# A change to a kernel

A Trainium2 kernel in Tile. Each change is traced through the code before it is run; then its result is given, and at the end why.

## The inputs

The reference program's inputs, by name, type and shape:

~~~text
x: float32 [16, 64, 256]
ctx_1024: float32 [16, 1601, 256]
L0_xattn_Wq: float32 [256, 256]
L0_xattn_bq: float32 [256]
L0_xattn_Wk: float32 [256, 256]
L0_xattn_bk: float32 [256]
L0_xattn_Wv: float32 [256, 256]
L0_xattn_bv: float32 [256]
L0_xattn_Wo: float32 [256, 256]
L0_xattn_bo: float32 [256]
L0_attn_weight_q: float32 [256, 256]
L0_attn_weight_k: float32 [256, 256]
L0_attn_weight_v: float32 [256, 256]
L0_attn_theta: float32 [256]
L0_ffn_in_proj_w: float32 [768, 256]
L0_ffn_in_proj_b: float32 [768]
L0_ffn_out_proj_w: float32 [256, 256]
L0_ffn_out_proj_b: float32 [256]
L0_ffn_ln1_g: float32 [256]
L0_ffn_ln1_b: float32 [256]
L0_ffn_ln2_g: float32 [256]
L0_ffn_ln2_b: float32 [256]
L0_ffn_wg: float32 [256, 8]
L0_ffn_w1: float32 [8, 256, 1024]
L0_ffn_b1: float32 [8, 1024]
L0_ffn_w2: float32 [8, 1024, 256]
L0_ffn_b2: float32 [8, 256]
L1_xattn_norm_w: float32 [256]
L1_xattn_norm_b: float32 [256]
L1_xattn_norm1_w: float32 [256]
L1_xattn_norm1_b: float32 [256]
L1_xattn_Wq: float32 [256, 256]
L1_xattn_bq: float32 [256]
L1_xattn_Wk: float32 [256, 256]
L1_xattn_bk: float32 [256]
L1_xattn_Wv: float32 [256, 256]
L1_xattn_bv: float32 [256]
L1_xattn_Wo: float32 [256, 256]
L1_xattn_bo: float32 [256]
L1_attn_input_weights: float32 [256, 256]
L1_attn_xis: float32 [256]
L1_attn_proj_matrix: float32 [256, 256]
L1_ffn_q_node_w: float32 [15, 256]
L1_ffn_q_node_b: float32 [15]
L1_ffn_q_w1: float32 [16, 256, 64]
L1_ffn_q_b1: float32 [16, 64]
L1_ffn_q_w2: float32 [16, 64, 256]
L1_ffn_q_b2: float32 [16, 256]
L1_ffn_k_node_w: float32 [15, 256]
L1_ffn_k_node_b: float32 [15]
L1_ffn_k_w1: float32 [16, 256, 64]
L1_ffn_k_b1: float32 [16, 64]
L1_ffn_k_w2: float32 [16, 64, 256]
L1_ffn_k_b2: float32 [16, 256]
L1_ffn_v_node_w: float32 [15, 256]
L1_ffn_v_node_b: float32 [15]
L1_ffn_v_w1: float32 [16, 256, 64]
L1_ffn_v_b1: float32 [16, 64]
L1_ffn_v_w2: float32 [16, 64, 256]
L1_ffn_v_b2: float32 [16, 256]
~~~

## The kernel

This version passes the check below. Parts that the changes do not touch are left out, as marked.

~~~python
import math
from contextlib import ExitStack
from itertools import islice
import concourse.bass as bass
import concourse.tile as tile
from concourse import mybir
from concourse._compat import with_exitstack
from concourse.masks import make_identity
F32 = mybir.dt.float32
I32 = mybir.dt.int32
AF = mybir.ActivationFunctionType
ALU = mybir.AluOpType
AX = mybir.AxisListType
PSUM = bass.MemoryType.PSUM
P = 128
D = 256
B = 16
NQ = 64
NT = B * NQ
NB = NT // P
S = 1601
NC = 13
TAIL = S - 12 * P
SCH = [(0, 512), (512, 512), (1024, 512), (1536, S - 1536)]
PARTS = [(0, 4, 4 * P), (4, 3, 3 * P), (7, 3, 3 * P), (10, 3, S - 10 * P)]
# ... lines 26 to 31 stand in the diff
EPS = 1e-5
GAMMA = 0.96875
TOP_K = 32
NE = 8
CAP = NT // NE
# ... lines 37 to 75 left out
):
    nc = tc.nc
    const = ctx.enter_context(tc.tile_pool(name="const", bufs=1))
    small = ctx.enter_context(tc.tile_pool(name="small", bufs=3))
    def load_square(pool, src, n, name):
        t = pool.tile([P, n, 2, D], F32, name=name, tag=name)
        nc.gpsimd.dma_start(
            out=t.rearrange("p n c o -> p (n c) o"),
            in_=src.rearrange("(m p) o -> p m o", p=P),
# ... lines 85 to 94 left out
    def col(name, i):
        at, n = COLS[name]
        assert i < n
        return cols[:, at + i : at + i + 1]
# ... lines 99 to 111 left out
    def evacuate(dst, src):
        turn[0] += 1
        if turn[0] % 2:
            nc.scalar.copy(dst, src)
        else:
            nc.vector.tensor_copy(dst, src)
    def moments(src, k0, n, scale=1.0, bias=eps):
        st = small.tile([P, NB, 6], F32, name="ln_st", tag="ln_st")
        mv = small.tile([P, NB, 2], F32, name="ln_mv", tag="ln_mv")
        for k in range(n):
            nc.vector.bn_stats(out=st[:, k, :], in_=src[:, k0 + k, :])
            nc.vector.bn_aggr(out=mv[:, k, :], in_=st[:, k, :])
        rstd = small.tile([P, NB], F32, name="ln_rstd", tag="ln_rstd")
        nc.scalar.activation(rstd[:, 0:n], mv[:, 0:n, 1], AF.Sqrt, bias=bias, scale=scale)
# ... lines 126 to 128 left out
    def layernorm(dst, src, scale=1.0, bias=eps, halves=HALVES, shared=False):
        for k0, n in halves:
            mv, rstd = moments(src, k0, n, scale, bias)
# ... lines 132 to 136 left out
            for k in range(n):
                if shared and k % 2:
                    nc.scalar.activation(
                        dst[:, k0 + k, :], src[:, k0 + k, :], AF.Identity,
                        bias=off[:, k : k + 1], scale=rstd[:, k : k + 1],
                    )
                    continue
                nc.vector.tensor_scalar(
                    dst[:, k0 + k, :], src[:, k0 + k, :], mv[:, k, 0:1], rstd[:, k : k + 1],
                    ALU.subtract, ALU.mult,
                )
    def transposed(src, pool, write, halves=(0, 1)):
        for half in halves:
            for c in range(2):
                ps = pool.tile([P, 512], F32, name="ps_t", tag="mm")
                for j in range(4):
                    nc.tensor.transpose(
                        ps[:, j * P : (j + 1) * P],
                        src[:, half * 4 + j, c * P : (c + 1) * P],
                        ident,
                    )
                write(c, half, ps)
    def to_cols(dst):
        def write(c, half, ps):
            evacuate(dst[:, c, half * 512 : (half + 1) * 512], ps)
        return write
    def project_T(pool, w, src, write, halves=(0, 1)):
        for half in halves:
            for oc in range(2):
                ps = pool.tile([P, 512], F32, name="ps_p", tag="mm")
                for dc in range(2):
                    nc.tensor.matmul(
                        ps,
                        lhsT=w[:, dc, oc * P : (oc + 1) * P],
                        rhs=src[:, dc, half * 512 : (half + 1) * 512],
# ... lines 172 to 174 left out
                write(oc, half, ps)
    def project(pool, w, src, write):
        for k in range(NB):
            ps = pool.tile([P, D], F32, name="ps_n", tag="mm")
            for dc in range(2):
                nc.tensor.matmul(
                    ps,
                    lhsT=src[:, dc, k * P : (k + 1) * P],
# ... lines 183 to 186 left out
            write(k, ps)
    def biased(dst, name):
        def write(oc, half, ps):
            nc.scalar.activation(
                dst[:, oc, half * 512 : (half + 1) * 512], ps, AF.Identity, bias=col(name, oc)
            )
        return write
# ... lines 194 to 202 left out
    with ExitStack() as ph:
        wp = ph.enter_context(tc.tile_pool(name="x0_w", bufs=1))
        act = ph.enter_context(tc.tile_pool(name="x0_act", bufs=1))
        memp = ph.enter_context(tc.tile_pool(name="x0_mem", bufs=6))
        work = ph.enter_context(tc.tile_pool(name="x0_work", bufs=2))
        ps_s = ph.enter_context(tc.tile_pool(name="x0_ps_s", bufs=1, space=PSUM))
        ps_m = ph.enter_context(tc.tile_pool(name="x0_ps_m", bufs=3, space=PSUM))
        ps_u = ph.enter_context(tc.tile_pool(name="x0_ps_u", bufs=1, space=PSUM))
# ... lines 211 to 213 left out
        def turned_pair(k, mems, memTs):
            for h in range(2):
                mems.append(load_mem(memp, 2 * k + h))
                memTs.append(work.tile([P, 2, S], F32, name="mT", tag="mT"))
            for n0, n in SCH:
                for h in range(2):
                    for dc in range(2):
                        pt = ps_m.tile([P, 512], F32, name="pt", tag="mm")
                        for j in range((n + P - 1) // P):
                            c = n0 // P + j
                            nc.tensor.transpose(
                                pt[:, j * P : j * P + chunk(c)],
# ... lines 226 to 228 left out
                        nc.scalar.copy(memTs[h][:, dc, n0 : n0 + n], pt[:, 0:n])
                        yield
        xnT = act.tile([P, 2, NT], F32, name="xnT", tag="b")
        qT = act.tile([P, 2, NT], F32, name="qT", tag="c")
# ... lines 233 to 235 left out
        def queries(half):
            xn = act.tile([P, NB // 2, D], F32, name="xn", tag=f"a{half}")
            k0, n = HALVES[half]
            mv, rstd = moments(X, k0, n)
            for k in range(n):
                latest[0] = nc.vector.tensor_scalar(
                    xn[:, k, :], X[:, k0 + k, :], mv[:, k, 0:1], rstd[:, k : k + 1],
                    ALU.subtract, ALU.mult,
                ).ins
            for c in range(2):
                pt = ps_m.tile([P, 512], F32, name="ps_t", tag="mm")
                for j in range(4):
                    nc.tensor.transpose(
                        pt[:, j * P : (j + 1) * P], xn[:, j, c * P : (c + 1) * P], ident
                    )
                to_cols(xnT)(c, half, pt)
            project_T(ps_m, wqT, xnT, biased(qT, "L0_xattn_bq"), (half,))
            qkT = act.tile([P, 2, NT // 2], F32, name="qkT", tag=f"a{half}")
            qkTs.append(qkT)
            project_T(ps_m, wk, qT, lambda oc, _, ps: evacuate(qkT[:, oc, :], ps), (half,))
            ps = ps_m.tile([P, NB // 2], F32, name="ps_b", tag="mm")
            for k in range(n):
                for oc in range(2):
                    nc.tensor.matmul(
                        ps[:, k : k + 1],
                        lhsT=qT[:, oc, (k0 + k) * P : (k0 + k + 1) * P],
                        rhs=col("L0_xattn_bk", oc),
# ... lines 263 to 269 left out
        for _ in turned_pair(0, first_mems, first_memTs):
# ... lines 271 to 291 left out
        def choose(sco):
# ... lines 293 to 295 left out
            nmax = small.tile([P, 1], F32, name="nmax", tag="nmax")
            for r in range(TOP_K // 8):
                t8 = top[:, r * 8 : (r + 1) * 8]
                src = sco if r == 0 else left
# ... lines 300 to 305 left out
            tot = small.tile([P, 1], F32, name="tot", tag="tot")
# ... lines 307 to 313 left out
        def gather(k, mems, pr, rtot):
            aT = work.tile([P, NC, P], F32, name="aT", tag="aT", bufs=1)
            for c0 in range(0, NC, 4):
                pt = ps_m.tile([P, 512], F32, name="pt", tag="mm")
# ... lines 318 to 344 left out
            pt = ps_m.tile([P, D], F32, name="pt2", tag="mm")
# ... lines 346 to 354 left out
        for k in range(NB + 2):
            last = gather(k - 2, *chosen.pop(k - 2)) if k >= 2 else iter(())
# ... lines 357 to 380 left out
    x1 = ctx.enter_context(ExitStack())
# ... lines 382 to 387 left out
    wq, wk, wv, wo = (w_x[:, i, :, :] for i in range(4))
# ... lines 389 to 396 left out
        for _ in range(3):
# ... lines 398 to 421 left out
    def turned_mem(mt, mT, pool):
        for part, dc in TURN_STEPS:
            c0, nch, n = PARTS[part]
            pt = pool.tile([P, 512], F32, name="pt", tag="mm")
# ... lines 426 to 432 left out
            nc.scalar.activation(
                mT[:, dc, c0 * P : c0 * P + n], pt[:, 0:n], AF.Identity,
                bias=col("L1_norm_b", dc), scale=col("L1_norm_w", dc),
# ... lines 436 to 439 left out
    def keys(mT, kT, pool):
        for part, oc in KEY_STEPS:
            c0, _, n = PARTS[part]
# ... lines 443 to 479 left out
            pool.tile([P, 2, S], F32, name="kT", tag="kT"),
# ... lines 481 to 486 left out
    def run(steps):
        for _ in steps:
            pass
    kvs_of[0] = x1.enter_context(tc.tile_pool(name="x1_kv0", bufs=1))
    with ExitStack() as ph:
        wp = ph.enter_context(tc.tile_pool(name="rt_w", bufs=1))
        act = ph.enter_context(tc.tile_pool(name="rt_act", bufs=1))
        ps_m = ph.enter_context(tc.tile_pool(name="rt_ps", bufs=6, space=PSUM))
# ... lines 495 to 507 left out
        pos = act.tile([P, NQ], F32, name="pos")
        nc.gpsimd.iota(
            pos, pattern=[[1, NQ]], base=1, channel_multiplier=0,
# ... lines 511 to 518 left out
        xn = act.tile([P, NB, D], F32, name="xn")
        layernorm(xn, X)
        xnT = act.tile([P, 2, NT], F32, name="xnT")
        transposed(xn, ps_m, to_cols(xnT))
        def turned(dst):
            def write(oc, half, ps):
# ... lines 525 to 531 left out
        qT = act.tile([P, 2, NT], F32, name="qT")
        kT = act.tile([P, 2, NT], F32, name="kT")
# ... lines 534 to 558 left out
    with ExitStack() as ph:
        wp = ph.enter_context(tc.tile_pool(name="ff_w", bufs=1))
        keep = ph.enter_context(tc.tile_pool(name="ff_keep", bufs=1))
        dram = ph.enter_context(
            tc.tile_pool(name="ff_dram", bufs=1, space=bass.MemoryType.DRAM)
        )
        ps_m = ph.enter_context(tc.tile_pool(name="ff_ps", bufs=2, space=PSUM))
# ... lines 566 to 581 left out
        with ExitStack() as sub:
            act = sub.enter_context(tc.tile_pool(name="mha_act", bufs=1))
            work = sub.enter_context(tc.tile_pool(name="mha_work", bufs=2))
# ... lines 585 to 604 left out
            qT = act.tile([P, 2, NT], F32, name="qT")
            kT = act.tile([P, 2, NT], F32, name="kT")
# ... lines 607 to 614 left out
            for gg in range(NB // 2):
                aTs = []
                for par, pool in ((0, ps_e), (1, ps_o)):
                    ps = pool.tile([P, 4, P], F32, name="ps_h", tag="sc")
                    for i in range(4):
                        t0 = (gg * 2 + i // 2) * P
                        lo = par * 64
                        nc.tensor.matmul(
                            ps[:, i, :],
                            lhsT=qT[lo : lo + 64, i % 2, t0 : t0 + P],
                            rhs=kT[lo : lo + 64, i % 2, t0 : t0 + P],
# ... lines 626 to 628 left out
                    sm = work.tile([P, 4, P], F32, name="sm", tag=f"sm{par}")
# ... lines 630 to 643 left out
                    pt = ps_m.tile([P, 4, P], F32, name="pt", tag="mm")
                    for i in range(4):
                        nc.tensor.transpose(pt[:, i, :], sm[:, i, :], ident)
                    aT = work.tile([P, 4, P], F32, name="aT", tag=f"aT{par}")
                    evacuate(aT, pt)
                    aTs.append(aT)
# ... lines 650 to 661 left out
                for oc in range(2):
                    evacuate(
                        oT[:, oc, :].rearrange("p (l n) -> p n l", n=NQ)[:, gg * 16 : (gg + 1) * 16, :],
                        po[:, oc, :, :].rearrange("p g (n l) -> p (g n) l", l=B),
# ... lines 666 to 670 left out
        def scaled(dst, src, g, then, halves=HALVES):
            for k0, n in halves:
                mv, rstd = moments(src, k0, n)
                for k in range(n):
                    nc.vector.scalar_tensor_tensor(
                        dst[:, k0 + k, :], src[:, k0 + k, :], mv[:, k, 0:1], row(g),
# ... lines 677 to 687 left out
        with ExitStack() as sub:
            act = sub.enter_context(tc.tile_pool(name="moe_act", bufs=1))
            work = sub.enter_context(tc.tile_pool(name="moe_work", bufs=2))
            ew = sub.enter_context(tc.tile_pool(name="moe_ew", bufs=2))
            ps_x = sub.enter_context(tc.tile_pool(name="moe_ps", bufs=4, space=PSUM))
# ... lines 693 to 702 left out
            nc.gpsimd.iota(
                spare, pattern=[[P, NB]], base=NT, channel_multiplier=1,
# ... lines 705 to 711 left out
            before = act.tile([P, P], F32, name="before")
            nc.gpsimd.memset(before, 1.0)
            nc.gpsimd.affine_select(
                out=before, in_=before, pattern=[[1, P]], compare_op=ALU.is_ge, fill=0.0,
                base=-1, channel_multiplier=-1,
            )
            y1T = act.tile([P, 2, NT], F32, name="y1T", tag="y1T")
# ... lines 719 to 742 left out
            nc.vector.tensor_tensor(cand, gates, gval.unsqueeze(2).to_broadcast(wide), ALU.is_equal)
# ... lines 744 to 746 left out
            mask = act.tile(wide, F32, name="mask")
            nc.vector.tensor_tensor(mask, first.unsqueeze(2).to_broadcast(wide), ranks, ALU.is_equal)
            ps = ps_x.tile([P, NB, NE], F32, name="ps_c", tag="mm")
            nc.tensor.matmul(ps, lhsT=before, rhs=mask, start=True, stop=False)
            for k in range(1, NB):
                nc.tensor.matmul(
                    ps[:, k:NB, :],
                    lhsT=ones,
                    rhs=mask[:, k - 1 : k, :].to_broadcast([P, NB - k, NE]),
# ... lines 756 to 758 left out
            nc.vector.tensor_tensor(cand, ps, mask, ALU.mult)
# ... lines 760 to 771 left out
            nc.vector.tensor_scalar(slot, slot, float(NT - 1), None, ALU.min)
# ... lines 773 to 776 left out
            for k in range(NB):
                sent.append(nc.gpsimd.indirect_dma_start(
# ... lines 779 to 796 left out
            dT = act.tile([P, 2, NT], F32, name="dT")
            transposed(dsp, ps_x, to_cols(dT))
            b1_at = COLS["moe_b1"][0]
            for e in range(NE):
                w1, w2, b2 = experts.pop(e) if e in experts else load_expert(e)
                hT = work.tile([P, 8, CAP], F32, name="hT", tag="hT")
                for g in range(2):
# ... lines 804 to 815 left out
                    nc.vector.tensor_tensor(
                        hT[:, g * 4 : (g + 1) * 4, :], ps,
# ... lines 818 to 820 left out
                for f in range(8):
                    nc.tensor.matmul(
                        ps, lhsT=hT[:, f, :], rhs=w2[:, f, :], start=(f == 0), stop=False
                    )
                nc.tensor.matmul(ps, lhsT=ones[0:1, :], rhs=b2, start=False, stop=True)
                ye = work.tile([P, D], F32, name="ye", tag="ye")
                nc.scalar.copy(ye, ps)
# ... lines 828 to 832 left out
            for half in HALVES:
                for k in range(half[0], half[0] + half[1]):
                    back = work.tile([P, D], F32, name="back", tag="back", bufs=4)
# ... lines 836 to 843 left out
    for b in range(2):
        run(fetch(b))
    for b in range(2):
        mTs[b] = new_mT()
        run(turned_mem(mems.pop(b), mTs[b], ps_early))
        if b == 0:
            kvs[0] = new_kv(0)
            mT = mTs.pop(0)
            run(keys(mT, kvs[0][0], ps_early))
            run(values(mT, kvs[0][1], ps_early, nc.scalar.copy))
            run(fetch(2))
    early.close()
    kvs_of[1] = x1.enter_context(tc.tile_pool(name="x1_kv1", bufs=1))
    dram = x1.enter_context(tc.tile_pool(name="x1_dram", bufs=1, space=bass.MemoryType.DRAM))
# ... lines 858 to 863 stand in the diff
    def load_fff(f, first, second):
        if first is not None:
            fw1[f] = first[:, 0:2048].rearrange("p (c h) -> p c h", c=2)
            nc.sync.dma_start(out=fw1[f], in_=fff_w1[f].rearrange("(c p) h -> p c h", p=P))
        if second is not None:
            fw2[f] = second[:, 0:2048].rearrange("p (m o) -> p m o", m=8)
            nc.sync.dma_start(out=fw2[f], in_=fff_w2[f].rearrange("(m p) o -> p m o", p=P))
    def fb2_home():
        return home["K0"][0:16, 2048 : 2048 + 3 * D].rearrange("p (f o) -> p f o", f=3)
    def first_homes():
        for name in "AC":
            t = memp.tile([P, NC, D], F32, name="memt", tag="memt")
            home[name] = t.rearrange("p c d -> p (c d)")
        home["M"] = new_mT().rearrange("p c s -> p (c s)")
        nc.sync.dma_start(
            out=home["A"][:, 2048:3072].rearrange("p (m o) -> p m o", o=D),
            in_=w_rf.rearrange("(m p) o -> p m o", p=P),
        )
        misc = home["C"][:, 3072:3328]
# ... lines 883 to 886 left out
        load_fff(0, home["A"], home["M"])
# ... lines 888 to 900 left out
    def misc_of(name):
        misc = home["C"][:, 3072:3328]
        if name == "nodes":
            return misc[:, 0:90].rearrange("p (c n) -> p c n", c=2)
# ... lines 905 to 910 stand in the diff
        return home["M"][:, 2048:3072] if i == 3 else home["V1"][:, 0:1024]
    def by_tokens(place):
        return place.rearrange("p (k d) -> p k d", d=D)
    def by_features(place):
        return place.rearrange("p (c t) -> p c t", c=2)
    def norm_steps(dst, src):
        st = small.tile([P, 4, 6], F32, name="c_st", tag="c_st", bufs=1)
        mv = small.tile([P, 4, 2], F32, name="c_mv", tag="c_mv", bufs=1)
# ... lines 919 to 925 stand in the diff
            nc.gpsimd.tensor_scalar(
                dst[:, k, :], src[:, k, :], off[:, k : k + 1], rs[:, k : k + 1],
# ... lines 928 to 936 stand in the diff
                nc.tensor.transpose(
# ... lines 938 to 944 stand in the diff
            for j in range(2):
                for dc in range(2):
                    nc.tensor.matmul(
                        ps[:, j, :],
                        lhsT=srcT[:, dc, (k + j) * P : (k + j + 1) * P],
                        rhs=w[:, dc, :],
                        start=(dc == 0),
# ... lines 952 to 958 stand in the diff
        b0, b1, b2, b3 = (block_of(i) for i in ((0, 1, 2, 3) if h == 0 else (1, 2, 3, 4)))
        wrf = home["A"][:, 2048:3072].rearrange("p (n c o) -> p n c o", n=2, c=2)
        iwT, gT = wrf[:, 0, :, :], wrf[:, 1, :, :]
        nab = home["A"][:, 3072:3328]
        wfT = spare_rows[:, 0:512].rearrange("p (c o) -> p c o", c=2)
        oh, on, onT = by_tokens(b0), by_tokens(b1), by_features(b2)
# ... lines 965 to 970 left out
        def rates(dst, src, sq, n):
            for rc in range(2):
                rcs = slice(rc * P, (rc + 1) * P)
                pf = ps_m.tile([P, 512], F32, name="pf", tag="mm")
                for dc in range(2):
                    nc.tensor.matmul(
                        pf[:, 0:n], lhsT=gT[:, dc, rcs], rhs=src[:, dc, :],
# ... lines 978 to 984 left out
                nc.scalar.activation(dst[:, rc, :], pf[:, 0:n], AF.Exp, bias=col("xis", rc))
                yield
        if h == 0:
            nc.gpsimd.tensor_tensor(
                gT, gT, row("xis").unsqueeze(1).to_broadcast([P, 2, D]), ALU.mult
            )
            nc.gpsimd.tensor_tensor(nab, row("xis"), row("xis"), ALU.mult)
            nc.gpsimd.tensor_scalar(nab, nab, -0.5, None, ALU.mult)
# ... lines 993 to 999 stand in the diff
        )
        nc.gpsimd.tensor_tensor(Xh, Xh, oh, ALU.add)
# ... lines 1002 to 1034 stand in the diff
            for dc in range(2):
                nc.tensor.matmul(
                    ps[:, k, :],
                    lhsT=xnT[:, dc, k * P : (k + 1) * P],
# ... lines 1039 to 1045 left out
        at = spare_rows[:, at0 + 180 : at0 + 360].rearrange("p (k n) -> p k n", n=NODES)
        cur = spare_rows[:, at0 + 360 : at0 + 372]
        bit = spare_rows[:, at0 + 372 : at0 + 384]
        nc.vector.tensor_tensor(
# ... lines 1050 to 1055 stand in the diff
        yield
        for _ in range(3):
            nc.vector.tensor_tensor(
                at, misc_of("node").unsqueeze(1).to_broadcast(wide),
                cur.unsqueeze(2).to_broadcast(wide), ALU.is_equal,
            )
            nc.vector.tensor_tensor(at, at, way, ALU.mult)
            nc.vector.reduce_sum(out=bit, in_=at, axis=AX.X)
            nc.vector.tensor_scalar(cur, cur, 2.0, 1.0, ALU.mult, ALU.add)
# ... lines 1065 to 1074 stand in the diff
        nc.vector.memset(even, 0.0)
        for j in range(4):
            nc.vector.memset(even[32 * j : 32 * j + 16, :], 0.25)
        odd = act.tile([P, 1], F32, name="odd")
# ... lines 1079 to 1081 left out
        for oc in range(2):
            for h in range(2):
                nc.vector.tensor_tensor(
                    hbias[:, oc, h : h + 1], col("L1_bq", oc), halves[h], ALU.mult
# ... lines 1086 to 1090 left out
        qnT = act.tile([P, 2, NT], F32, name="qnT", tag="a")
        def normed(dst, wname, bname):
            def write(c, half, ps):
                nc.scalar.activation(
                    dst[:, c, half * 512 : (half + 1) * 512], ps, AF.Identity,
                    bias=col(bname, c), scale=col(wname, c),
                )
            return write
        qh = act.tile([P, 2, B, 2, NQ], F32, name="qh", tag="qh")
        def head_pairs(oc, half, ps):
            for h in range(2):
                nc.scalar.activation(
                    qh[:, oc, half * 8 : (half + 1) * 8, h, :],
                    ps.rearrange("p (b q) -> p b q", q=NQ),
                    AF.Identity, bias=hbias[:, oc, h : h + 1], scale=halves[h],
# ... lines 1106 to 1117 left out
        def score(b, oc, part, kT):
            c0, nch, n = PARTS[part]
            scs = [ps_s.tile([P, 512], F32, name=f"sc{j}", tag=f"sc{j}") for j in range(4)]
            for j in range(4):
                rs = slice(32 * j, 32 * j + 32)
                nc.tensor.matmul(
                    scs[j][:, 0:n],
                    lhsT=qh[rs, oc, b, :, :],
                    rhs=kT[rs, oc, c0 * P : c0 * P + n],
# ... lines 1127 to 1130 left out
        def negmax(j, oc, part, sc, nmax):
            n = PARTS[part][2]
            nm = nmax[:, oc * 4 + j, part : part + 1]
            nc.vector.reduce_max(out=nm, in_=sc[:, 0:n], axis=AX.X, negate=True)
            return nm
        def exponent(j, oc, part, sc, nm, tot):
            n = PARTS[part][2]
            blk = oc * 4 + j
            aj = work.tile([P, 512], F32, name="a", tag=f"a{j}", bufs=2)
            nc.scalar.activation(
                aj[:, 0:n], sc[:, 0:n], AF.Exp, bias=nm, accum_out=tot[:, blk, part : part + 1]
            )
            return aj
        def turn_over(part, a, then):
            c0, nch, n = PARTS[part]
            aTs = []
            for c in range(nch):
                m = chunk(c0 + c)
                pt = ps_m.tile([P, 512], F32, name="pt", tag="mm")
                for j in range(4):
                    nc.tensor.transpose(
                        pt[0:m, j * P : (j + 1) * P], a[j][:, c * P : c * P + m], ident
                    )
                aT = work.tile([P, 512], F32, name="aT", tag="aT", bufs=5)
                if c == 1:
                    nc.scalar.copy(aT[0:m, :], pt[0:m, :])
                    then()
                else:
                    nc.vector.tensor_copy(aT[0:m, :], pt[0:m, :])
                aTs.append(aT)
            return aTs
        def weigh(oc, part, aTs, v, pos):
            c0, nch, n = PARTS[part]
            po = ps_m.tile([P, P], F32, name="po", tag="mm")
            for c in range(nch):
                m = chunk(c0 + c)
                for j in range(4):
                    blk = oc * 4 + j
                    nc.tensor.matmul(
                        po[32 * j : 32 * j + 32, :],
                        lhsT=v[0:m, c0 + c, blk * 32 : (blk + 1) * 32],
                        rhs=aTs[c][0:m, j * P : (j + 1) * P],
                        start=(c == 0),
# ... lines 1174 to 1180 stand in the diff
            nc.vector.tensor_reduce(out=low, in_=nmax, axis=AX.X, op=ALU.min)
            wt = small.tile(wide, F32, name="wt", tag="wt")
# ... lines 1183 to 1190 stand in the diff
            nc.vector.tensor_tensor(wt, wt, low.unsqueeze(2).to_broadcast(wide), ALU.mult)
            wtp = wt.rearrange("p g a -> p a g")
            for a0 in range(0, NPART, 2):
                pt = ps_m.tile([P, 512], F32, name="pt3", tag="mm")
                for i in range(4):
                    nc.tensor.transpose(
                        pt[:, i * P : (i + 1) * P], pos[:, a0 + i // 2, i % 2, :], ident
                    )
                view = pt.rearrange("p (a g h e) -> p a g h e", a=2, h=2, e=16)
                for h in range(2):
                    sl = slice(h * NQ, (h + 1) * NQ)
                    nc.vector.tensor_tensor(
                        parts[sl, a0 : a0 + 2, :, :], view[sl, :, :, h, :],
                        wtp[sl, a0 : a0 + 2, :].unsqueeze(3).to_broadcast([NQ, 2, 8, 16]),
                        ALU.mult,
# ... lines 1206 to 1212 stand in the diff
                sl = slice(h * NQ, (h + 1) * NQ)
                nc.gpsimd.tensor_tensor(
                    to[:, :, h, :], both[sl, 0, :, :], both[sl, 1, :, :], ALU.add
# ... lines 1216 to 1223 left out
        units = [(b, part, oc) for b in range(B) for part in range(NPART) for oc in range(2)]
        state = {}
        joining = made_k = made_v = turns = norms = late = iter(())
        a = None
        with tc.manual_schedule(engines=order):
            for u in range(len(units) + 1):
# ... lines 1230 to 1236 stand in the diff
                    if b + 1 < B:
                        kvs[b + 1] = new_kv(b + 1)
                        mT = mTs.pop(b + 1)
                        made_k = keys(mT, kvs[b + 1][0], ps_m)
                        made_v = values(mT, kvs[b + 1][1], ps_m, nc.vector.tensor_copy)
                    if b + 2 < B:
                        mTs[b + 2] = new_mT()
                        turns = turned_mem(mems.pop(b + 2), mTs[b + 2], ps_m)
                    if b + 3 < B:
                        norms = fetch(b + 3)
                    if b == B - 2:
                        first_homes()
                        late = after_attention(0)
                    if b == B - 1:
                        home["M2"] = new_mT().rearrange("p c s -> p (c s)")
                        load_fff(1, home["M2"], None)
                if now == (B - 1, 0, 1):
                    kT0, v0 = new_kv(0)
                    home["K0"] = kT0.rearrange("p c s -> p (c s)")
                    home["V0"] = v0.rearrange("p c d -> p (c d)")
                    load_fff(1, None, home["K0"])
                    load_fff(2, home["V0"], None)
                if now is not None:
                    b, part, oc = now
                    kT, _, _, nmax, tot = state[b]
                    scs = score(b, oc, part, kT)
                next(made_k, None)
                new, nms = [], []
                if now is not None:
                    for j in range(4):
                        nms.append(negmax(j, oc, part, scs[j], nmax))
                def weights(j):
                    if now is not None:
                        new.append(exponent(j, oc, part, scs[j], nms[j], tot))
                weights(0)
# ... lines 1272 to 1278 stand in the diff
                    weights(3)
                next(made_v, None)
                if u % 8 in (1, 2, 3):
                    next(joining, None)
                if u % 8 >= 3:
                    for _ in range(4):
                        next(norms, None)
# ... lines 1286 to 1308 stand in the diff
        home["K1"] = kT1.rearrange("p c s -> p (c s)")
        home["V1"] = v1.rearrange("p c d -> p (c d)")
        load_fff(2, None, home["K1"])
        nc.gpsimd.dma_start(
            out=fb2_home(), in_=fff_b2.rearrange("f l o -> l f o")
# ... lines 1314 to 1336 stand in the diff
                    nc.tensor.matmul(
                        ps,
                        lhsT=fw1[f][:, dc, m * P : (m + 1) * P],
                        rhs=xnT[:, dc, :],
# ... lines 1341 to 1354 stand in the diff
                    ocs = slice(oc * P, (oc + 1) * P)
                    ps = ps_f.tile([P, 512], F32, name="ps_o2", tag="mm")
                    for m in range(8):
                        nc.tensor.matmul(
                            ps, lhsT=fw2[f][:, m, ocs], rhs=hT[:, m, :], start=(m == 0), stop=False
                        )
                        if m % 3 == 2:
                            yield
                    nc.tensor.matmul(ps, lhsT=fb2[:, f, ocs], rhs=sel, start=False, stop=True)
                    evacuate((qT if f == 0 else kT)[:, oc, hs], ps)
                    yield
            else:
                for j in range(4):
                    ps = ps_f.tile([P, D], F32, name="ps_v", tag="mm")
                    for m in range(8):
                        nc.tensor.matmul(
                            ps, lhsT=hT[:, m, j * P : (j + 1) * P], rhs=fw2[f][:, m, :],
                            start=(m == 0), stop=False,
                        )
                        if m == 3:
                            yield
                    nc.tensor.matmul(
                        ps, lhsT=sel[:, j * P : (j + 1) * P], rhs=fb2[:, f, :],
                        start=False, stop=True,
                    )
                    evacuate(v[:, h * 4 + j, :], ps)
                    yield
        def attended(h):
            k0 = h * 4
            probs = home["K1"][:, 2048:2560].rearrange("p (k t) -> p k t", t=P)
            aT = home["K1"][:, 2560:3072].rearrange("p (k t) -> p k t", t=P)
            sm = home["V1"][:, 3072:3328].rearrange("p (k t) -> p k t", t=NQ)
            ps = ps_f.tile([P, 4, NQ], F32, name="ps_s", tag="mm")
            for j in range(4):
                for hh in range(2):
                    t0 = (k0 + j) * P + hh * NQ
                    for oc in range(2):
                        nc.tensor.matmul(
                            ps[hh * NQ : (hh + 1) * NQ, j, :],
                            lhsT=qT[:, oc, t0 : t0 + NQ],
                            rhs=kT[:, oc, t0 : t0 + NQ],
                            start=(oc == 0),
                            stop=(oc == 1),
                        )
            mx = small.tile([P, 4], F32, name="mx4", tag="mx4")
            nc.vector.reduce_max(out=mx, in_=ps, axis=AX.X)
            nc.vector.tensor_tensor(
                sm, ps, mx.unsqueeze(2).to_broadcast([P, 4, NQ]), ALU.subtract
            )
            yield
            for hh in range(2):
                hs = slice(hh * NQ, (hh + 1) * NQ)
                nc.scalar.activation(probs[hs, :, hs], sm[hs, :, :], AF.Exp, scale=1.0 / 16.0)
            rs = small.tile([P, 4], F32, name="rs4", tag="rs4")
            nc.vector.reduce_sum(out=rs, in_=probs, axis=AX.X)
            nc.vector.reciprocal(rs, rs)
            yield
            pt = ps_f.tile([P, 4, P], F32, name="pt", tag="mm")
            for j in range(4):
                nc.tensor.transpose(pt[:, j, :], probs[:, j, :], ident)
            evacuate(aT, pt)
            yield
            for j in range(4):
# ... lines 1418 to 1457 stand in the diff
        return np.reshape(v, (-1, P)).T
    in_b = i["L0_ffn_in_proj_b"]
    vectors = {
        "L0_xattn_bq": i["L0_xattn_bq"], "L0_xattn_bk": i["L0_xattn_bk"],
# ... lines 1462 to 1477 left out
    return {
        "x": np.reshape(i["x"], (NT, D)),
        "mem": i["ctx_1024"],
        "cols": np.concatenate([by_partition(vectors[n]) for n in COLS], axis=1),
        "rows": np.concatenate(
            [broadcast[n] for n in ROWS] + [i[f"L1_ffn_{f}_node_b"] for f in "qkv"]
# ... lines 1484 to 1501 left out
        "node_wT": np.concatenate([i[f"L1_ffn_{f}_node_w"].T for f in "qkv"], axis=1),
        "fff_w1": np.stack(
            [np.reshape(np.transpose(i[f"L1_ffn_{f}_w1"], (1, 0, 2)), (D, NT)) for f in "qkv"]
        ),
        "fff_w2": np.stack([np.reshape(i[f"L1_ffn_{f}_w2"], (NT, D)) for f in "qkv"]),
        "fff_b2": np.stack([i[f"L1_ffn_{f}_b2"] for f in "qkv"]),
    }
def kernel(**inputs):
    import numpy as np
    import concourse.bacc as bacc
    from concourse.bass_utils import run_bass_kernel_spmd
    nc = bacc.Bacc("TRN2", target_bir_lowering=False, num_devices=1)
    arrays, args = {}, []
    for name, a in _laid_out({k: np.asarray(v) for k, v in inputs.items()}).items():
        a = np.ascontiguousarray(a)
        arrays[f"in_{name}_dram"] = a
        args.append(
            nc.dram_tensor(
# ... lines 1520 to 1522 left out
    args.append(nc.dram_tensor("out_0_dram", (NT, D), F32, kind="ExternalOutput").ap())
# ... lines 1524 to 1526 left out
    return np.reshape(r.results[0]["out_0_dram"], (B, NQ, D))
~~~

## The check

Each version is built for the chip and then run in the instruction-level simulator with its race detector on. The run must end, and the outputs must be finite and agree with the reference within bounds. A version can fail by a data race, a semaphore race, a deadlock, NaN or inf, wrong values, a read of memory that it has not written, or a refusal by the build. The simulator fills memory that was never written with NaN and refuses most reads of bytes that still belong to an earlier tile. Tile gives a tile its slot at its first write; tiles of one tag take their slots in the order in which the code first writes them, while other ready work may be reordered; a deadlock over slots is found when the kernel is built.

## Change 1, to the kernel above

~~~diff
--- before.py
+++ after.py
@@ -26,6 +26,7 @@
 NPART = len(PARTS)
 KEY_STEPS = ((1, 0), (3, 0), (3, 1), (1, 1), (2, 0), (2, 1), (0, 0), (0, 1))
 TURN_STEPS = ((3, 0), (3, 1), (1, 0), (1, 1), (2, 0), (2, 1), (0, 0), (0, 1))
+LATE_STEPS = {0: 1, 2: 2, 3: 2, 4: 1, 5: 1, 6: 2, 8: 1, 9: 1, 10: 1, 11: 1, 12: 2, 14: 1, 15: 1}
 VALUE_STEPS = (2, 1, 1, 2, 2, 2, 2, 1)
 NEG = -3.0e38
 MASKED = -1.0e30
@@ -858,6 +859,12 @@
     ps_m = x1.enter_context(tc.tile_pool(name="x1_ps_m", bufs=4, space=PSUM))
     by_head = dram.tile([B, 16, NQ, 16], F32, name="by_head")
     order = {mybir.EngineType.PE, mybir.EngineType.DVE, mybir.EngineType.Activation}
+    def last_places():
+        place = home["V1"]
+        return (
+            place[:, 1024:1536].rearrange("p (a g e) -> p a g e", a=NPART, e=16),
+            place[:, 1536:1792].rearrange("p (a g e) -> p a g e", a=2, e=16),
+        )
     home, state_of = {}, {}
     fw1, fw2 = [None] * 3, [None] * 3
     spare_rows = rows[:, 0 : ROWS.index("L1_bq") * D]
@@ -905,6 +912,9 @@
         return {
             "node": misc[:, 90:105], "leaf_no": misc[0:16, 105:106], "leaf_of": misc[:, 106:114],
         }[name]
+    def pause(n):
+        for _ in range(n):
+            yield
     def block_of(i):
         if i < 3:
             return home["C"][:, i * 1024 : (i + 1) * 1024]
@@ -919,7 +929,7 @@
         for k in range(4):
             nc.vector.bn_stats(out=st[:, k, :], in_=src[:, k, :])
             nc.vector.bn_aggr(out=mv[:, k, :], in_=st[:, k, :])
-            if k % 2:
+            if k == 1:
                 yield
         rs, off = inverse_root(mv[:, :, 1], mv[:, :, 0], 4, "c")
         for k in range(4):
@@ -928,9 +938,7 @@
                 ALU.add, ALU.mult,
             )
         yield
-        yield
-        yield
-    def turned_steps(src, write):
+    def turned_half(src, write):
         for c in range(2):
             pt = ps_m.tile([P, 512], F32, name="pt4", tag="mm")
             for j in range(4):
@@ -938,7 +946,6 @@
                     pt[:, j * P : (j + 1) * P], src[:, j, c * P : (c + 1) * P], ident
                 )
             write(c, pt)
-            yield
     def by_pairs(w, srcT, write):
         for k in (0, 2):
             ps = ps_m.tile([P, 2, D], F32, name="ps_2", tag="mm")
@@ -952,7 +959,6 @@
                         stop=(dc == 1),
                     )
             write(k, ps)
-            yield
     def after_attention(h):
         k0 = h * 4
         Xh = X[:, k0 : k0 + 4, :]
@@ -993,7 +999,6 @@
             sq_w = b2[:, 0:512].rearrange("p (c o) -> p c o", c=2)
             nc.gpsimd.tensor_tensor(sq_w, iwT, iwT, ALU.mult)
             yield
-            yield
         yield from norm_steps(on, oh)
         nc.gpsimd.tensor_tensor(
             oh, oh, row("L1_bo").unsqueeze(1).to_broadcast([P, 4, D]), ALU.add
@@ -1002,33 +1007,38 @@
         if h == 0:
             yield from rates(wfT, iwT, sq_w, D)
         else:
-            yield
-            yield
-        yield from turned_steps(on, lambda c, pt: nc.scalar.activation(
+            yield from pause(4)
+        turned_half(on, lambda c, pt: nc.scalar.activation(
             onT[:, c, :], pt, AF.Identity,
             bias=col("L1_norm1_b", c), scale=col("L1_norm1_w", c),
         ))
         yield
-        yield from by_pairs(wo, onT, lambda k, ps: nc.vector.tensor_tensor(
+        yield from pause(h)
+        by_pairs(wo, onT, lambda k, ps: nc.vector.tensor_tensor(
             Xh[:, k : k + 2, :], Xh[:, k : k + 2, :], ps, ALU.add
         ))
+        yield
         xn, xnT, sq, fT = by_tokens(b1), by_features(b3), by_features(b0), by_features(b2)
         yield from norm_steps(xn, Xh)
+        yield from pause(3 * h)
         def squared(c, pt):
             nc.scalar.copy(xnT[:, c, :], pt)
             nc.gpsimd.tensor_tensor(sq[:, c, :], xnT[:, c, :], xnT[:, c, :], ALU.mult)
-        yield from turned_steps(xn, squared)
+        turned_half(xn, squared)
         yield
-        yield
+        yield from pause(2 * h)
         yield from rates(fT, xnT, sq, 512)
-        yield
-        yield from by_pairs(wfT, fT, lambda k, ps: nc.vector.scalar_tensor_tensor(
+        yield from pause(h)
+        by_pairs(wfT, fT, lambda k, ps: nc.vector.scalar_tensor_tensor(
             Xh[:, k : k + 2, :], ps, 1.0 / 256.0, Xh[:, k : k + 2, :], ALU.mult, ALU.add
         ))
+        yield
         xn, xnT = by_tokens(b1), by_features(b0)
         yield from norm_steps(xn, Xh)
-        yield from turned_steps(xn, lambda c, pt: nc.scalar.copy(xnT[:, c, :], pt))
+        yield from pause(3 * h)
+        turned_half(xn, lambda c, pt: nc.scalar.copy(xnT[:, c, :], pt))
         yield
+        yield from pause(h)
         n3 = 3 * NODES
         ps = ps_m.tile([P, 4, n3], F32, name="ps_t2", tag="mm")
         for k in range(4):
@@ -1050,6 +1060,7 @@
             way.rearrange("p (k f) n -> p k (f n)", f=3), ps,
             rows[:, len(ROWS) * D :].unsqueeze(1).to_broadcast([P, 4, n3]), ALU.add,
         )
+        state_of[h] = (xnT, cur.rearrange("p (k f) -> p k f", f=3))
         yield
         nc.vector.tensor_scalar(way, way, 0.0, None, ALU.is_ge)
         nc.vector.tensor_scalar(cur, way[:, :, 0], 1.0, None, ALU.add)
@@ -1065,10 +1076,9 @@
             nc.vector.tensor_tensor(cur, cur, bit, ALU.add)
             yield
         nc.vector.tensor_scalar(cur, cur, -float(NODES), None, ALU.add)
-        state_of[h] = (xnT, cur.rearrange("p (k f) -> p k f", f=3))
         yield
+    act = x1.enter_context(tc.tile_pool(name="x1_act", bufs=1))
     with ExitStack() as ph:
-        act = ph.enter_context(tc.tile_pool(name="x1_act", bufs=1))
         work = ph.enter_context(tc.tile_pool(name="x1_work", bufs=2))
         ps_s = ph.enter_context(tc.tile_pool(name="x1_ps_s", bufs=1, space=PSUM))
         even = act.tile([P, 1], F32, name="even")
@@ -1174,7 +1184,7 @@
                         stop=(c == nch - 1),
                     )
             nc.scalar.copy(pos[:, part, oc, :], po)
-        def collect(b, pos, nmax, tot):
+        def collect(b, pos, nmax, tot, places):
             k, lo = b // 2, (b % 2) * NQ
             wide = [P, 8, NPART]
             low = small.tile([P, 8], F32, name="low", tag="low")
@@ -1183,8 +1193,12 @@
             nc.gpsimd.tensor_tensor(wt, low.unsqueeze(2).to_broadcast(wide), nmax, ALU.subtract)
             nc.scalar.activation(wt, wt, AF.Exp)
             nc.gpsimd.tensor_tensor(tot, tot, wt, ALU.mult)
-            parts = work.tile([P, NPART, 8, 16], F32, name="parts", tag="parts", bufs=1)
+            if places is None:
+                parts = work.tile([P, NPART, 8, 16], F32, name="parts", tag="parts", bufs=1)
+                both = work.tile([P, 2, 8, 16], F32, name="both", tag="both", bufs=1)
             yield
+            if places is not None:
+                parts, both = places()
             low = small.tile([P, 8], F32, name="low", tag="low")
             nc.vector.reduce_sum(out=low, in_=tot, axis=AX.X)
             nc.vector.reciprocal(low, low)
@@ -1206,7 +1220,6 @@
                     )
                 if a0 == 0:
                     yield
-            both = work.tile([P, 2, 8, 16], F32, name="both", tag="both", bufs=1)
             nc.gpsimd.tensor_tensor(both, parts[:, 0:2, :, :], parts[:, 2:4, :, :], ALU.add)
             to = o[lo : lo + NQ, k, :].rearrange("p (g h e) -> p g h e", h=2, e=16)
             for h in range(2):
@@ -1230,7 +1243,7 @@
                 now = units[u] if u < len(units) else None
                 if now is not None and now[1:] == (0, 0):
                     b = now[0]
-                    pos = work.tile([P, NPART, 2, P], F32, name="pos", tag="pos", bufs=2)
+                    pos = act.tile([P, NPART, 2, P], F32, name="pos", tag="pos", bufs=2)
                     nmax = small.tile([P, 8, NPART], F32, name="nmax", tag="nmax")
                     tot = small.tile([P, 8, NPART], F32, name="tot", tag="tot")
                     state[b] = (*kvs.pop(b), pos, nmax, tot)
@@ -1272,7 +1285,6 @@
                 next(made_k, None)
                 weights(1)
                 weights(2)
-                next(late, None)
                 if u > 0:
                     aTs = turn_over(units[u - 1][1], a, lambda: weights(3))
                 else:
@@ -1286,23 +1298,21 @@
                 if u % 8 == 7:
                     run(norms)
                 next(turns, None)
-                next(late, None)
+                for _ in range(LATE_STEPS.get(u - 8 * (B - 2), 0)):
+                    next(late)
                 if u > 0:
                     last = units[u - 1]
                     _, v, last_pos, last_nmax, last_tot = state[last[0]]
                     weigh(last[2], last[1], aTs, v, last_pos)
                 next(made_v, None)
                 if u > 0 and last[1:] == (NPART - 1, 1):
-                    joining = collect(last[0], last_pos, last_nmax, last_tot)
+                    joining = collect(
+                        last[0], last_pos, last_nmax, last_tot,
+                        last_places if last[0] == B - 1 else None,
+                    )
                     del state[last[0]]
-                if u >= 8 * (B - 1):
-                    next(late, None)
                 a = new
-            run(late)
-            run(joining)
     with ExitStack() as ph:
-        out_of = ph.enter_context(tc.tile_pool(name="ft_qk", bufs=1))
-        hid = ph.enter_context(tc.tile_pool(name="ft_hid", bufs=2))
         work = ph.enter_context(tc.tile_pool(name="ft_work", bufs=2))
         ps_f = ph.enter_context(tc.tile_pool(name="ft_ps", bufs=4, space=PSUM))
         kT1, v1 = new_kv(1)
@@ -1314,23 +1324,39 @@
         )
         fb2 = fb2_home()
         leaf_no, leaf_of = misc_of("leaf_no"), misc_of("leaf_of")
-        qT = out_of.tile([P, 2, NT], F32, name="qT")
-        kT = out_of.tile([P, 2, NT], F32, name="kT")
+        qT = act.tile([P, 2, NT], F32, name="qT", tag="a")
+        kT = act.tile([P, 2, NT], F32, name="kT", tag="b")
+        hTs = (
+            work.tile([P, 8, 512], F32, name="hT0", bufs=1),
+            act.tile([P, 8, 512], F32, name="hT1", tag="qh"),
+        )
+        sels = (
+            home["M2"][0:16, 2048:2560], home["M2"][0:16, 2560:3072], home["V0"][0:16, 2048:2560]
+        )
         v = home["V1"][:, 1024:3072].rearrange("p (k d) -> p k d", d=D)
-        def hidden(h, f, hT, keep):
-            name = "qkv"[f]
-            xnT, leaf = state_of[h]
-            leafb = work.tile([P, 512], F32, name="leafb", tag="leafb")
-            sel = work.tile([16, 512], F32, name="sel", tag="sel")
-            keep.append(sel)
+        PARTS_OF = [(h, f) for h in range(2) for f in range(3)]
+        leafbs = {}
+        def leaves(i):
+            h, f = PARTS_OF[i]
+            leaf = state_of[h][1]
+            leafbs[i] = work.tile([P, 512], F32, name="leafb", tag="leafb")
             ps = ps_f.tile([P, 4, P], F32, name="ps_l", tag="mm")
             for j in range(4):
                 dg = work.tile([P, P], F32, name="dg", tag="dg", bufs=3)
                 nc.vector.tensor_scalar(dg, ident, leaf[:, j, f : f + 1], None, ALU.mult)
                 nc.tensor.matmul(ps[:, j, :], lhsT=ones, rhs=dg, start=True, stop=True)
-            nc.scalar.copy(leafb, ps.rearrange("p j t -> p (j t)"))
-            nc.vector.tensor_scalar(sel, leafb[0:16, :], leaf_no, None, ALU.is_equal)
-            yield
+            nc.scalar.copy(leafbs[i], ps.rearrange("p j t -> p (j t)"))
+            nc.vector.tensor_scalar(
+                sels[i % 3], leafbs[i][0:16, :], leaf_no, None, ALU.is_equal
+            )
+        def masked(i, m):
+            part = hTs[i % 2][:, m, :]
+            nc.vector.scalar_tensor_tensor(
+                part, leafbs[i], leaf_of[:, m : m + 1], part, ALU.is_equal, ALU.mult
+            )
+        def hidden(i):
+            h, f = PARTS_OF[i]
+            xnT = state_of[h][0]
             for m in range(8):
                 ps = ps_f.tile([P, 512], F32, name="ps_h", tag="mm")
                 for dc in range(2):
@@ -1341,14 +1367,13 @@
                         start=(dc == 0),
                         stop=(dc == 1),
                     )
-                r = work.tile([P, 512], F32, name="r", tag="r", bufs=3)
-                nc.scalar.activation(r, ps, AF.Relu, bias=col(f"{name}_b1", m))
-                nc.vector.scalar_tensor_tensor(
-                    hT[:, m, :], leafb, leaf_of[:, m : m + 1], r, ALU.is_equal, ALU.mult
-                )
-                yield
-        def given(h, f, hT, keep):
-            sel = keep[0]
+                nc.scalar.activation(
+                    hTs[i % 2][:, m, :], ps, AF.Relu, bias=col("qkv"[f] + "_b1", m)
+                )
+                yield m
+        def given(i):
+            h, f = PARTS_OF[i]
+            hT, sel = hTs[i % 2], sels[i % 3]
             hs = slice(h * 512, (h + 1) * 512)
             if f < 2:
                 for oc in range(2):
@@ -1418,40 +1443,72 @@
                 k = k0 + j
                 ps = ps_f.tile([P, D], F32, name="ps_f", tag="mm")
                 nc.tensor.matmul(ps, lhsT=aT[:, j, :], rhs=v[:, k, :], start=True, stop=True)
-                y = work.tile([P, 512], F32, name="r", tag="r", bufs=3)[:, 0:D]
+                y = home["V0"][:, 2560 + j % 3 * D : 2560 + (j % 3 + 1) * D]
                 nc.vector.scalar_tensor_tensor(
                     y, ps, rs[:, j : j + 1], X[:, k, :], ALU.mult, ALU.add
                 )
                 nc.sync.dma_start(out=out[k * P : (k + 1) * P, :], in_=y)
                 yield
         nc.gpsimd.memset(home["K1"][:, 2048:2560], 0.0)
+        todo = []
+        def mask(n):
+            while n > 0 and todo and todo[0][0] in leafbs:
+                masked(*todo.pop(0))
+                n -= 1
         def networks():
-            parts = [(h, f) for h in range(2) for f in range(3)]
-            hTs, kept, steps = {}, {}, {}
-            for i, (h, f) in enumerate(parts):
-                hTs[i] = hid.tile([P, 8, 512], F32, name="hT", tag="hT")
-                kept[i] = []
-                steps[i] = hidden(h, f, hTs[i], kept[i])
-                before = given(*parts[i - 1], hTs[i - 1], kept[i - 1]) if f else iter(())
-                yield from islice(steps[i], 3)
+            for i, (h, f) in enumerate(PARTS_OF):
+                steps = hidden(i)
+                def more(n):
+                    for m in islice(steps, n):
+                        todo.append((i, m))
+                        yield
+                if i == 0:
+                    for m in steps:
+                        todo.append((0, m))
+                        next(joining if m < 3 else late, None)
+                        yield
+                    run(joining)
+                    run(late)
+                    leaves(0)
+                    continue
+                yield from more(1)
+                if i == 1:
+                    leaves(1)
+                yield from more(3 if i == 1 else 2)
+                before = given(i - 1) if f else iter(())
+                while todo and todo[0][0] < i:
+                    mask(1)
                 yield from islice(before, 3)
-                yield from (steps[i] if f == 2 else before)
-                yield from (before if f == 2 else steps[i])
-                if f == 2:
-                    yield from given(h, f, hTs[i], kept[i])
+                if f < 2:
+                    yield from before
+                    yield from more(2)
+                    leaves(i + 1)
+                    yield from more(8)
+                    continue
+                yield from more(8)
+                yield from before
+                mask(8)
+                last = given(i)
+                if h == 0:
+                    yield from islice(last, 6)
+                    run(beside[0])
+                    leaves(i + 1)
+                else:
+                    run(beside[0])
+                    beside[0] = attended(1)
+                yield from last
+        beside = [after_attention(1)]
         with tc.manual_schedule(engines=order):
-            beside = after_attention(1)
             for step, _ in enumerate(networks()):
-                if step == 44:
-                    run(beside)
-                if step == 52:
-                    beside = attended(0)
+                if step == 56:
+                    run(beside[0])
+                    beside[0] = attended(0)
+                mask(2)
                 if step >= 10:
-                    next(beside, None)
-                if step >= 10 and step % 4 == 3:
-                    next(beside, None)
-            run(beside)
-            run(attended(1))
+                    next(beside[0], None)
+                if 36 <= step < 56:
+                    next(beside[0], None)
+            run(beside[0])
 def _laid_out(i):
     import numpy as np
     def by_partition(v):
~~~

### Trace

1. Hunks in order.
- `LATE_STEPS`: a table of `late` advances, indexed by `u - 8 * (B - 2)`.
- `last_places`: views of `home["V1"]`, columns 1024:1536 and 1536:1792.
- `pause`; `norm_steps`, `turned_half`, `by_pairs`: fewer yields, and the last two become plain functions (pool `ps_m`, 4 slots).
- `after_attention`: new pacing, and `state_of[h]` set earlier.
- `act` moves to `x1`; `pos` moves to `act`.
- `collect`: takes `places`; `parts`/`both` are in `work` or in V1.
- Main loop: `next(late)` by table; the tails of `late` and `joining` leave the phase.
- Final phase: `qT`, `kT`, `hT1` in `act` tags a, b, qh; `hT0` in `work`; `sels` in M2 and V0; in-place masking; `y` in V0.
- `networks` is rewritten with `todo`, and `beside` is a one-element list advanced by the driver.

2. Does `next(late)` raise StopIteration, and is `state_of[0]` set before `hidden(0)`? The table sums to 1+2+2+1+1+2+1+1+1+1+2+1+1 = 17. Yields of `after_attention(0)` in the printed lines: 1 after `sq_w`, 2 in `norm_steps`, 2 in `rates`, then 1, 1, 2, 1, 2, 1, 2, 1, and 1 after `state_of[h] = ...`: 17. The 17th call falls at u = 127 and passes the assignment. Lines 965-970, 978-984 and 1039-1045 are left out; as printed the count fits. Yields 18 to 22 remain, and `next(joining if m < 3 else late, None)` supplies five for m = 3..7, with `run(late)` before `leaves(0)`. The leaf numbers are complete there.

3. Does the last `collect` find its places? It is created at u = 128, and its body starts in `networks`. `places()` runs after its first yield, when `home["V1"] = v1.rearrange(...)` has executed. `parts` needs 4*8*16 = 512 columns and `both` 256, so the views fit. Late binding of `work` does no harm, since `work.tile` is under `places is None`. `pos` is in `act` and `pt3` in `x1_ps_m`, both still open. PSUM: `ps_m` 4 banks plus `ps_f` 4 banks is 8, within the Trainium skill's PSUM page. `run(joining)` precedes every write of `v`, so the overlap with `v[:, 0:3, :]` is in program order and Tile tracks it.

4. Are the reused tags and views sound? `qh` holds 2*16*2*64 = 4096 floats and `hT1` 8*512 = 4096. `qT` is first written by `given(0)` and `kT` by `given(1)`, both after `run(joining)`. M2 has 3202 columns: `fw1[1]` takes 0:2048, the sels 2048:3072. V0 has 3328: `fw1[2]` 0:2048, sel 2048:2560, y 2560:3328. No overlap. The final phase drops `out_of` (16 KiB), one `hid` buffer, `sel` and `r`; growth there is small.

5. `networks`, trips i = 0 to 2. i = 0 gives steps 0..7 and `leaves(0)`. i = 1: `more(1)`, `leaves(1)`, `more(3)`, the loop empties every (0, m), `given(0)` yields 6 times, `more(2)`, `leaves(2)`, and `more(8)` yields the last 2: steps 8..21. i = 2: 1 + 2, three of `given(1)`, five of hidden, three of `given(1)`, `mask(8)`, six of `given(2)`, then `run(beside[0])` and `leaves(3)`, then two: steps 22..43. Could the while loop spin for ever? `mask(1)` needs `todo[0][0] in leafbs`, and `leafbs[0]` and `leafbs[1]` were set in time. It ends.

6. Are `leafb` slots (2) and `hTs` reused too soon? `leaves(2)` follows all masks of part 0, `leaves(3)` all of part 1, `leaves(4)` all of part 2, `leaves(5)` all of part 3. `hidden(2)` writes `hTs[0]` after `given(0)` ended, and `hidden(3)` writes `hTs[1]` after `given(1)`. `sels[0]` is rewritten by `leaves(3)`, after `given(0)`. In order. `hidden(3)` needs `state_of[1]`, and `run(beside[0])` completed `after_attention(1)`.

7. Trips i = 3 and 4. i = 3 has 8 hidden yields, steps 44..51. i = 4 spans 52..65. At step 56 `beside[0] = attended(0)`; it needs the first halves of qT, kT and v, all written by `given(0..2)`. Good.

8. Trip i = 5, the last: is `v[:, 4..7, :]` written before `attended(1)` reads it? The lines are `run(beside[0])`, `beside[0] = attended(1)`, `yield from last` with `last = given(5)`. The driver calls `next(beside[0], None)` once after each yield, the second call being limited to `36 <= step < 56`.
- `given(5)`, f = 2, yields at `if m == 3` and after `evacuate(v[:, h * 4 + j, :], ps)`: two per j. Yield 2 follows the v4 write, 4 follows v5, 6 follows v6. Yield 7 is the middle of j = 3, and v7 is written between yields 7 and 8.
- `attended(1)`: call 1 ends after the subtraction, call 2 after the reciprocal, call 3 after `evacuate(aT, pt)`, then one call per j. So call 4 reads v4, call 5 v5, call 6 v6, call 7 v7.
- Call n comes right after yield n. Call 4 reads v4 (written by yield 2), call 5 reads v5 (by 4), call 6 reads v6 (by 6). Call 7 emits `rhs=v[:, k, :]` with k = 4 + 3 = 7, before the write of v7 is emitted.

9. Could the count be off by one? Setting `beside[0]` happens inside the resumption of `networks` that also runs `last` to its first yield, so call 1 does follow yield 1. Neither generator has left-out lines in this stretch: from `yield` after `evacuate(aT, pt)` the loop body runs `k = k0 + j`, the matmul, `y`, the DMA and `yield`. The seventh call therefore does read early.

10. Could something else have written those bytes? v7 is V1 columns 1024 + 7*256 = 2816 to 3072. The new V1 tile is written at 1024:1792 by `last_places`, at 0:1024 as block 4, at 3072:3328 by `sm`, and at `v` by `given`. `given(2)` wrote `v[:, 0:4, :]` only, columns 1024:2048. Nothing writes 2816:3072 under this tile before the matmul; the slot still carries batch 15's values there. Tile derives dependencies from program order, so the later `evacuate` becomes a write after the read, and no wait can supply the data. `manual_schedule` also keeps PE in written order. The old code ran `attended(1)` only after `networks()` had ended.

11. Weighing. The remaining places close in the printed lines: the generator counts, V1 reuse, masks, slots. The early read of `v[:, 7, :]` does not depend on the schedule: the last matmul of `attended(1)` takes bytes that its tile has not been given. The simulator should refuse it as unwritten or foreign data; NaN in the last 128 rows or wrong values would be the lesser alternatives. Forecast: failure by that read.

Verdict before the run: it reads memory that it has not written, or goes out of bounds (chance of passing: 4 in 100).

### Result

The version read memory that it had not written, or went out of bounds.

~~~text
RuntimeError: Attempt to read data for sbuf tensor v_14257 (id: 1548) accessed memory that's potentially conflicting with
  - v_12929 (line 482, id: 1390)
~~~

## Trying a fix

Step 8 found it: `v_14257` is the final phase's V1 tile, whose columns 2816:3072 still carry `v_12929`, likely batch 15's values. A repair must put call 7 after the v7 write, hence after yield 8; one yield of `last` before `attended(1)` starts supplies that.

~~~diff
--- before.py
+++ after.py
@@ -1495,4 +1495,5 @@
                     leaves(i + 1)
                 else:
+                    yield from islice(last, 1)
                     run(beside[0])
                     beside[0] = attended(1)
~~~

Call n of `attended(1)` now follows yield n + 1 of `given(5)`: calls 4 to 7 read v4 to v7 after yields 5 to 8, while the writes precede yields 2, 4, 6 and 8. No space is added, and `islice` takes exactly one yield. PSUM pressure stays at one open `ps_v` beside one `attended` tile, within four slots. The remaining risk is a fault after this late read, or a race reported only at the end; a pass is likely. Chance of passing: 90 in 100.

The patched version passed the check.

The pass confirms that v7 is now emitted before its read, in the simulator; the patched version was not run on a chip. The patch cures the fault. It gives up little: all of `attended(1)` starts one yield later, calls 1 to 6 included, though call 7 alone needed it. The printed code shows no second place to mend. The cause's "likely batch 15's values" guesses at left-out lines. The message gives neither the batch nor the columns, and the lines of `new_kv` that make `v` are left out; that `v_14257` is V1's tile rests on step 8's count and on the pass once that read alone was put after its write.

## Why change 1 failed

A reader advanced in step with its writer must have each call follow the write it needs in the program. Tile takes dependencies from program order, so a write emitted later cannot supply an earlier read. Before the change, `run(attended(1))` came only after the driver loop over `networks()` had ended. A chip would be harmed too (not run): the matmul would multiply stale bytes into the last 128 output rows.

The trace in hindsight. The forecast was right, and step 8 decided it by counting yields. Step 9 closes the off-by-one doubt, and step 10's columns hold. Step 10's remark that `manual_schedule` keeps PE order rests on a builder call whose effect is not stated, and its naming of batch 15 leans on left-out lines of `new_kv`; step 2's count of 17 rests partly on left-out lines. The built program settles the space that step 4 did not sum. The patched version settles the late-step count for the simulator.

To carry over. When a change advances a reading generator beside the one that writes its data, count the yields of both through the last trip and check that each read is emitted after its write, because Tile derives dependencies from program order and no wait can supply a later write.
